# A change to a kernel

A Trainium2 kernel in raw Bass for eight cores. Each change is traced through the code before it is run; then its result is given, and at the end why.

## The inputs

From the reference program:

~~~python
kernel_name = 'mk_decoder_postln_d2_seqx_r8_da4d16'
~~~

The reference program's inputs, by name, type and shape, before any split over the cores:

~~~text
x: float32 [4, 256, 256]
ctx_512: float32 [4, 256, 64]
L0_attn_Wq: float32 [256, 256]
L0_attn_Wk: float32 [256, 256]
L0_attn_Wv: float32 [256, 256]
L0_attn_Wo: float32 [256, 256]
L0_attn_Wg: float32 [256, 256]
L0_attn_v_emb0: float32 [256]
L0_attn_v_emb1: float32 [256]
L0_xattn_Wq: float32 [64, 64]
L0_xattn_Wk: float32 [64, 64]
L0_xattn_gamma_raw: float32 []
L0_ffn_w_gate: float32 [1024, 256]
L0_ffn_w_up: float32 [1024, 256]
L0_ffn_w_down: float32 [256, 1024]
L1_attn_WQ_w: float32 [256, 256]
L1_attn_WQ_b: float32 [256]
L1_attn_WO_w: float32 [256, 256]
L1_attn_WO_b: float32 [256]
L1_attn_WKc_w: float32 [64, 256]
L1_attn_WKu_w: float32 [256, 64]
L1_attn_WVc_w: float32 [64, 256]
L1_attn_WVu_w: float32 [256, 64]
L1_ffn_router_gate: float32 [8, 256]
L1_ffn_expert_gate_up: float32 [8, 256, 256]
L1_ffn_expert_down: float32 [8, 128, 256]
~~~

## The kernel

This version passes the check below. Parts that the changes do not touch are left out, as marked.

~~~python
from contextlib import ExitStack
import numpy as np
import concourse.bass as bass
from concourse import mybir
NCORES = 8
P = 128
B, S, D = 4, 256, 256
TPS = S // P
CH = D // P
HALF = P // 2
DC = 64
H0, D0 = 32, 8
HA, DA = 16, 16
HX, DX, KV = 32, 8, 8
G0 = 4
I0 = 32 // D0
GX = HX // KV
THIRD = 3
# ... lines 19 to 27 left out
MAGIC = 12582912.0
# ... lines 29 to 39 left out
C_KB = C_MAG + 1
C_PERM = C_KB + 1
C_MKQ = C_PERM + P
QCOLS = P + HALF
C_MQK = C_MKQ + QCOLS
NCONST = C_MQK + S
# ... lines 46 to 50 left out
FIRST_COLS = 2 * CH * S
NEAR_COLS = S + 2 * DC + NEARLY
UNITS = CH * G0
NCH = -(-UNITS // THIRD)
# ... lines 55 to 58 left out
def shape_constants(half):
# ... lines 60 to 62 left out
    own = half * HALF + np.arange(HALF)
    order = np.concatenate([own, (1 - half) * HALF + np.arange(HALF)])
    perm = (np.arange(P)[:, None] == order[None, :]).astype(np.float32)
    mkq = np.where(order[:, None] > own[None, :], NEG, 0.0)
    token = np.concatenate([t * P + own for t in range(TPS)])
# ... lines 68 to 71 left out
    centred = h.copy()
    centred[:, 0] = 0.0
    return np.concatenate([
        centred, h, centred, -h, np.tile(np.arange(NE), (P, 1)), np.full((P, 1), MAGIC),
        p % 32 == DA, perm, mkq, np.zeros((P, HALF)), mkq, mqk], 1).astype(np.float32)
# ... lines 77 to 95 left out
def bank(M, i, n=1):
    return M.PS[:, i:i + n, :].rearrange("p a b -> p (a b)")
def norm_stats(M, dve, t, x, tiles, stats):
    nc = M.nc
    for k, tile in enumerate(tiles):
        last = nc.vector.bn_stats(M.ST[:, tile, :], x[:, k, :])
    link(dve, t, last)
    for k, tile in enumerate(tiles):
        last = nc.vector.bn_aggr(M.AG[:, tile, :], M.ST[:, tile, :])
    last.then_inc(stats, 1)
def norm_root(M, pool, t, tiles, stats, n, rooted, eps=EPS):
# ... lines 107 to 109 left out
    pool.wait_ge(stats, n)
    link(pool, t, nc.gpsimd.tensor_scalar(rs, M.AG[:, a:a + k, 1], eps, None, ALU.add))
# ... lines 112 to 115 left out
        last = M.nc.vector.tensor_scalar(out[:, k, :], x[:, k, :], M.AG[:, tile, 0:1], M.RS[:, tile:tile + 1],
                                         ALU.subtract, ALU.mult)
# ... lines 118 to 132 left out
def build_decoder(nc, inp, out):
    ctx = ExitStack()
    with ctx:
        M = Decoder(nc, inp, out)
        def sb(name, shape, dt=F32):
            return ctx.enter_context(nc.sbuf_tensor(name, shape, dt))
        M.CST = sb("CST", [P, NCONST])
        M.HAD = M.CST[:, C_HAD:C_HAD + 4 * P]
        M.NEAR = sb("NEAR", [P, NEAR_COLS])
        M.EARLY = M.NEAR[:, S + 2 * DC:NEAR_COLS]
        M.IDF = M.EARLY[:, E_ID:E_ID + P]
        M.DEC = M.EARLY[:, E_DEC:E_DEC + 2]
        M.IOTA = M.CST[:, C_IOTA:C_IOTA + NE]
        M.MAG = M.CST[:, C_MAG:C_MAG + 1]
        M.IDB = sb("IDB", [P, P], BF16)
        M.MKQ = sb("MKQ", [P, QCOLS], BF16)
        M.MQK = sb("MQK", [P, S], BF16)
        M.X = sb("X", [P, TPS, D])
        M.XO = sb("XO", [P, 1, D])
        M.XP = sb("XP", [P, HX, DX])
        M.TGT = sb("TGT", [P, CH, FF], BF16)
        M.TUT = sb("TUT", [P, CH, FF], BF16)
        M.TDT = sb("TDT", [P, FJ, D], BF16)
        M.SW = sb("SW", [P, 3])
        M.WARM = sb("WARM", [P, 512], BF16)
        M.MHALF = sb("MHALF", [P, 4])
        M.HALF = sb("HALF", [P, 1])
        M.ST = sb("ST", [P, TPS, 6])
        M.AG = sb("AG", [P, TPS, 2])
        M.RS = sb("RS", [P, TPS])
        M.CTX = sb("CTX", [P, TPS, DC])
        M.WQ = sb("WQ", [P, CH, 2 * D])
        M.WO = sb("WO", [P, CH, D])
        M.WCT = sb("WCT", [P, CH, P])
        M.WUT = sb("WUT", [P, 2 * D])
        M.BQ = sb("BQ", [P, HA // G0])
        M.WOB = sb("WOB", [P, D])
        M.WRT = sb("WRT", [P, CH, NE])
        M.GU = sb("GU", [P, NE // 2, CH, 4 * FI])
        M.DN = sb("DN", [P, NE, D])
        M.CS = sb("CS", [P, TPS, KV, SLOTS, DX], BF16)
        M.CR = sb("CR", [P, TPS * KV, DX])
        M.KX = sb("KX", [P, 2, KV // 2, S], BF16)
        M.VX = sb("VX", [P, TPS, KV, 32])
        M.QS = sb("QS", [P, HX, SLOTS, DX], BF16)
        M.PS = ctx.enter_context(nc.psum_tensor("PS", [P, 8, 512], F32))
        M.late_loaded, M.experts_loaded = sems(M, "late_loaded", "experts_loaded")
        M.dve_links, M.pool_links = (Tally(x) for x in sems(M, "dve_links", "pool_links"))
        M.stats, M.rooted = sems(M, "stats", "rooted")
        layer0_and_causal(M)
        cross_and_experts(M)
def layer0_and_causal(M):
    nc, inp = M.nc, M.inp
    NEAR0, NEAR1, FAR = (0, 0), (1, 1), (0, 1)
    STEPS = [(block, o, h) for block in (NEAR0, NEAR1, FAR) for o in range(CH) for h in range(2)]
# ... lines 188 to 191 left out
    with ExitStack() as local:
# ... lines 193 to 196 left out
        FIRST = sb("FIRST", [P, FIRST_COLS])
        XT = FIRST[:, 0:CH * S].rearrange("p (c t) -> p c t", c=CH)
        CW = M.NEAR[:, 0:S + 2 * DC]
        W = {n: sb("W" + n, [P, CH, D]) for n in "kvgo"}
        W["q"] = FIRST[:, CH * S:2 * CH * S].rearrange("p (c n) -> p c n", c=CH)
        EV = sb("EV", [P, 2 * CH])
        GAM = sb("GAM", [P, 6])
        RAW = [sb(f"RAW{k}", [P, 2048]) for k in range(3)]
        QK = sb("QK", [P, 2, CH, S])
        QT, KT = QK[:, 0], QK[:, 1]
        QM = sb("QM", [P, I0, CH, S])
# ... lines 208 to 211 left out
        QG = sb("QG", [P, 2, S])
        SIM = sb("SIM", [P, TPS, S])
        SIG = sb("SIG", [P, TPS, S])
        TK = sb("TK", [P, TPS, S])
# ... lines 216 to 220 left out
        OT = sb("OT", [P, CH, S])
# ... lines 222 to 233 left out
        both = PR[:, 4 * TPS + 2, :, :, :].rearrange("p g i q -> p (g i q)").bitcast(BF16)
# ... lines 235 to 238 left out
        (ld_c, ld_first, ld_near, ld_k, ld_v, ld_gate, ld_o, ld_raw0, ld_raw1, ld_raw2, warm, zeroed, made, ones, ev,
         gam_t, gam, gamma_scale, qg_ps, qg_sb, sim_ps, sim_sb, sig_t, sig_s, q_ps, k_ps, v_ps, g_ps, q_sb, picked_pool, picked_dve, picked_act, k_sb,
         v_sb, g_sb, score0, score1, score2, score3, exped, masked, weighed, cn, cT, normed, nT, o_sb, y_ps, summed_act, summed_dve, total,
         scale_sb, tern_gate, tern_up, tern_d, a_done, aT, signs, mixed, am1, scaled) = sems(M, *(
             "ld_c ld_first ld_near ld_k ld_v ld_gate ld_o ld_raw0 ld_raw1 ld_raw2 warm zeroed made ones ev "
             "gam_t gam gamma_scale qg_ps qg_sb sim_ps sim_sb sig_t sig_s q_ps k_ps v_ps g_ps q_sb picked_pool picked_dve picked_act k_sb "
             "v_sb g_sb score0 score1 score2 score3 exped masked weighed cn cT normed nT o_sb y_ps summed_act summed_dve total "
             "scale_sb tern_gate tern_up tern_d a_done aT signs mixed am1 scaled").split())
        (x_done, xT, xT_sb, yh, r1, r1T, q1T, gu, tanhd, hg, added, subbed, subbed_pool, hT, hT_sb, h2, am2, r2_0, r2_1, r2_last, r2T, q2T_0, q2T_1, q2T_last,
         dn) = sems(M, *(
             "x_done xT xT_sb yh r1 r1T q1T gu tanhd hg added subbed subbed_pool hT hT_sb h2 am2 r2_0 r2_1 r2_last r2T q2T_0 q2T_1 q2T_last "
# ... lines 250 to 254 left out
        attention = Causal(M, ONE=ONE, VM=FIRST[:, :], NMX=W["k"], XT=W["v"], LAT=QG, QT=W["g"], KT=RAW[0][:, 0:FF], PR=floats,
                           CN=RAW[0][:, FF:FF + HF], NT=RAW[0][:, FF + HF:FF + HF + D], OT=RAW[0][:, FF + HF + D:2 * FF],
                           Y=RAW[1][:, 0:D], OWN=RAW[1][:, D:2 * D], RD=RAW[1][:, 2 * D:2 * D + 4 * G0])
# ... lines 258 to 265 left out
        def _(sp):
# ... lines 267 to 273 left out
            sp.dma_start(M.X[:, :, :], inp["x"]).then_inc(ld_o, 16)
            sp.dma_start(W["g"][:, :, :], inp["Wg"]).then_inc(ld_gate, 16)
            sp.dma_start(RAW[2][:, :], inp["down"]).then_inc(ld_raw[2], 16)
            sp.dma_start(M.CST[:, :], inp["const"]).then_inc(ld_c, 16)
            for dst, n in ((M.CTX, "ctx"), (M.WQ, "WQ"), (M.WO, "WO"), (M.WCT, "WC"), (M.WRT, "WR")):
                sp.dma_start(dst[:, :, :], inp[n]).then_inc(M.late_loaded, 16)
            for dst, n in ((M.WUT, "WU"), (M.BQ, "bQ"), (M.WOB, "bO")):
# ... lines 281 to 284 left out
        def _(pe):
# ... lines 286 to 288 left out
            def by_feature(w, at, o, done):
                for c in range(CH):
                    last = nc.tensor.matmul(bank(M, at)[:, 0:S], W[w][:, c, o * P:(o + 1) * P], XT[:, c, :],
                                            start=c == 0, stop=c == CH - 1)
                last.then_inc(done, 1)
            def own_rows(i):
                return slice(DC * i, DC * i + DC)
            pe.wait_ge(ld_first, 16)
            for o in range(CH):
                by_feature("q", o, o, q_ps)
            pe.wait_ge(ld_near, 16)
            for i in range(TPS):
                last = nc.tensor.matmul(bank(M, 4 + i)[:, 0:S], CW[own_rows(i), S:S + 2 * DC], CW[own_rows(i), 0:S],
# ... lines 302 to 306 left out
            for i in range(TPS):
                last = nc.tensor.matmul(bank(M, 4 + i)[:, 0:S], QG[own_rows(i), i, i * P:(i + 1) * P], QG[own_rows(i), 1 - i, :],
# ... lines 309 to 311 left out
            def by_token(w, at, i, done):
                for c in range(CH):
                    last = nc.tensor.matmul(bank(M, at)[:, i * D:(i + 1) * D], XT[:, c, i * P:(i + 1) * P],
                                            W[w][:, c, :], start=c == 0, stop=c == CH - 1)
                last.then_inc(done, 1)
            def scores(s):
                (kt, qt), o, h = STEPS[s]
                for g in (2 * h, 2 * h + 1):
                    rows = slice(32 * g, 32 * g + 32)
                    nc.tensor.matmul(bank(M, 2 * (s % 3) + g % 2), KT[rows, o, kt * P:(kt + 1) * P],
# ... lines 322 to 327 left out
            def weigh(s):
# ... lines 329 to 333 left out
                for g in (2 * h, 2 * h + 1):
                    chunk, m = divmod(o * G0 + g, THIRD)
                    for i in range(I0):
                        last = nc.tensor.matmul(bank(M, 6 + qt)[32 * i:32 * i + 32, chunk * P:(chunk + 1) * P],
                                                VM[:, kt, V_AT[m] + chunk, i, :], PR[:, s, g % 2, i, :],
                                                start=kt == qt and o == 0 and g == 0, stop=o == CH - 1 and g == G0 - 1 and kt == 0)
                last.then_inc(weighed, 1)
            def turn_sums(qt):
                pe.wait_ge(cn, qt + 1)
                for c in range(NCH):
                    last = nc.tensor.transpose(bank(M, 6 + qt)[:, c * P:(c + 1) * P], CN[:, qt, c, :], M.IDF)
                last.then_inc(cT, 1)
            def turn_back(qt):
                pe.wait_ge(normed, qt + 1)
                for c in range(CH):
                    last = nc.tensor.transpose(bank(M, 6 + qt)[:, c * P:(c + 1) * P], NT[:, qt, c * P:(c + 1) * P], M.IDF)
# ... lines 350 to 394 left out
            def graph(i):
                nc.tensor.matmul(bank(M, GRAPH[i])[:, 0:S], M.IDF, SIG[:, i, :], start=True, stop=False)
                for j in range(TPS):
                    last = nc.tensor.matmul(bank(M, GRAPH[i])[:, j * P:(j + 1) * P], SIG[:, j, i * P:(i + 1) * P], M.IDF,
# ... lines 399 to 403 left out
            def turn_tokens(a):
                pe.wait_ge(mixed, a + 1)
                for c in range(CH):
                    last = nc.tensor.transpose(xbank(a)[:, c * P:(c + 1) * P], Y[:, a, c * P:(c + 1) * P], M.IDF)
                last.then_inc(xT, 1)
            def rotate(a):
                pe.wait_ge(xT_sb, a + 1)
# ... lines 411 to 414 left out
            def turn_rounded(a):
                pe.wait_ge(r1, a + 1)
                for c in range(CH):
                    last = nc.tensor.transpose(xbank(a)[:, c * P:(c + 1) * P], R1[a][:, c * P:(c + 1) * P], M.IDF)
# ... lines 419 to 430 left out
            def turn_hidden(a):
# ... lines 432 to 441 left out
                for half in range(2):
                    for j in range(HJ):
                        at = (half * HJ + j) * P
                        last = nc.tensor.transpose(hbank(a, half)[:, j * P:(j + 1) * P], src[:, at:at + P], M.IDF)
# ... lines 446 to 461 left out
            def turn_hidden_rounded(a):
                for half in range(2):
# ... lines 464 to 467 left out
                    for j in range(HJ):
                        at = (half * HJ + j) * P
                        last = nc.tensor.transpose(hbank(a, half)[:, j * P:(j + 1) * P], R2[a][:, at:at + P], M.IDF)
# ... lines 471 to 527 left out
        def _(act):
            act.preload_act_table(ACT.Exp)
            for o in range(CH):
                act.wait_ge(q_ps, o + 1)
                nc.scalar.activation(QT[:, o, :], bank(M, o)[:, 0:S], ACT.Tanh).then_inc(q_sb, 1)
            act.wait_ge(qg_ps, 1)
            nc.scalar.copy(QG[:, :, :], M.PS[:, 4:6, 0:S]).then_inc(qg_sb, 1)
            act.wait_ge(ld_near, 16)
            nc.scalar.activation(QM[:, I0 - 1, :, :], M.PS[:, 0:CH, 0:S], ACT.Tanh,
                                 scale=M.EARLY[:, E_PICK + I0 - 1:E_PICK + I0]).then_inc(picked_act, 1)
            act.wait_ge(k_ps, 1)
            nc.scalar.activation(KT[:, 0, :], bank(M, 6)[:, 0:S], ACT.Tanh).then_inc(k_sb, 1)
            act.wait_ge(sim_ps, 1)
            nc.scalar.copy(SIM[:, :, :], M.PS[:, 4:6, 0:S]).then_inc(sim_sb, 1)
            act.wait_ge(k_ps, CH)
            nc.scalar.activation(KT[:, 1, :], bank(M, 7)[:, 0:S], ACT.Tanh).then_inc(k_sb, 1)
# ... lines 544 to 553 left out
            def exponentials(s):
# ... lines 555 to 558 left out
                bias = M.DEC[:, 0:1] if kt == qt else M.DEC[:, 1:2]
                nc.scalar.activation(PR[:, s, :, :, :].rearrange("p g i q -> p (g i q)"), bank(M, 2 * (s % 3), 2), ACT.Exp,
                                     bias=bias, scale=0.125).then_inc(exped, 1)
            def affine(qt):
                act.wait_ge(nT, qt + 1)
                act.wait_ge(ev, 1)
                for c in range(CH):
                    nc.scalar.activation(OT[:, c, qt * P:(qt + 1) * P], bank(M, 6 + qt)[:, c * P:(c + 1) * P], ACT.Identity,
                                         bias=EV[:, CH + c:CH + c + 1], scale=EV[:, c:c + 1]).then_inc(o_sb, 1)
# ... lines 568 to 574 left out
            def not_under(k, half):
                act.wait_ge(scale_sb, 1)
                nc.scalar.activation(columns(OVER[k], half), columns(RAW[k][:, :], half), ACT.Sign, bias=HALVES[:, k:k + 1]).then_inc(signs, 1)
            def down_not_under():
                act.wait_ge(scale_sb, 2)
                nc.scalar.activation(OVER[2][:, :], RAW[2][:, :], ACT.Sign, bias=HALVES[:, 2:3]).then_inc(signs, 1)
            def tokens(a):
                act.wait_ge(xT, a + 1)
                nc.scalar.copy(FXT[a][:, :, :].rearrange("p c t -> p (c t)"), xbank(a)[:, 0:D]).then_inc(xT_sb, 1)
            def quantised(a):
                act.wait_ge(r1T, a + 1)
                nc.scalar.activation(Q1T[a][:, :, :].rearrange("p c t -> p (c t)"), xbank(a)[:, 0:D], ACT.Copy,
                                     bias=-MAGIC).then_inc(q1T, 1)
# ... lines 588 to 592 left out
            def hidden(a):
                for half in range(2):
                    act.wait_ge(hT, 2 * a + half + 1)
                    nc.scalar.copy(HT[a][:, half * HJ:(half + 1) * HJ, :].rearrange("p j t -> p (j t)"),
                                   hbank(a, half)).then_inc(hT_sb, 1)
            def rounded_hidden(a, half):
                act.wait_ge(am2, a + 1)
                nc.scalar.activation(R2[a][:, half * HF:(half + 1) * HF], hbank(a, half), ACT.Identity, bias=M.MAG,
                                     scale=SC[a][:, 10:11]).then_inc(r2[half], 1)
            def quantised_hidden(a, half):
                act.wait_ge(r2T, 2 * a + half + 1)
                nc.scalar.activation(Q2T[a][:, half * HJ:(half + 1) * HJ, :].rearrange("p j t -> p (j t)"), hbank(a, half), ACT.Copy,
                                     bias=-MAGIC).then_inc(q2T[half], 1)
# ... lines 606 to 613 left out
            nc.scalar.copy(CN[:, 0, :, :].rearrange("p c q -> p (c q)"), bank(M, 6)[:, 0:NCH * P]).then_inc(cn, 1)
# ... lines 615 to 623 left out
            nc.scalar.copy(CN[:, 1, :, :].rearrange("p c q -> p (c q)"), bank(M, 7)[:, 0:NCH * P]).then_inc(cn, 1)
# ... lines 625 to 657 left out
        def total_of(src, dst, first, size, h):
            lo, hi = halves(src, first, size, h)
            return nc.vector.tensor_tensor(halves(dst, first, size, h)[0], lo, hi, ALU.add)
# ... lines 661 to 663 left out
        def _(pool):
# ... lines 665 to 673 left out
            nc.gpsimd.memset(M.HALF[:, :], 0.5)
# ... lines 675 to 687 left out
            for i in range(1):
                nc.gpsimd.tensor_scalar(QM[:, i, :, :].rearrange("p o t -> p (o t)"), QT[:, :, :].rearrange("p o t -> p (o t)"),
# ... lines 690 to 694 left out
            nc.gpsimd.tensor_tensor(term, factor, v0, ALU.add).then_inc(ev, 1)
            pool.wait_ge(gam_t, 1)
            pool.wait_ge(made, 4)
            nc.gpsimd.tensor_scalar(GAM[:, 3:4], GAM[:, 0:1], 0.125, 0.125, ALU.mult, ALU.add)
            link(pool, t, nc.gpsimd.tensor_scalar(GAM[:, 1:2], GAM[:, 0:1], -0.5, 1.5, ALU.mult, ALU.add))
# ... lines 700 to 712 left out
            nc.gpsimd.tensor_scalar(v, v, 1.0, GAM[:, 3:4], ALU.add, ALU.mult).then_inc(sig_s, 1)
# ... lines 714 to 716 left out
            nc.gpsimd.tensor_copy(M.IDB[:, :], M.IDF)
            nc.gpsimd.tensor_copy(M.MKQ[:, :], M.CST[:, C_MKQ:C_MKQ + QCOLS])
            nc.gpsimd.tensor_copy(M.MQK[:, :], M.CST[:, C_MQK:C_MQK + S])
            def scaled_root(a):
                var, rs = VAR[:, a:a + 1], M.RS[:, a:a + 1]
                pool.wait_ge(M.stats, 2 * a + 2)
                link(pool, t, nc.gpsimd.tensor_scalar(var, M.AG[:, a:a + 1, 1], GAM[:, 4:5], None, ALU.add))
# ... lines 724 to 730 left out
            def normalised(a):
                pool.wait_ge(M.rooted, 2 * a + 2)
                nc.gpsimd.tensor_scalar(M.X[:, a, :], Y[:, a, :], M.AG[:, a, 0:1], M.RS[:, a:a + 1], ALU.subtract, ALU.mult).then_inc(x_done, 1)
            norm_root(M, pool, t, [0], M.stats, 1, M.rooted)
# ... lines 735 to 737 left out
            norm_root(M, pool, t, [1], M.stats, 3, M.rooted)
# ... lines 739 to 760 left out
            for a in range(TPS):
                norm_root(M, pool, t, [a], M.stats, 2 * TPS + a + 1, M.rooted)
            attention.gpsimd(pool)
        @block.vector
        def _(dve):
# ... lines 766 to 769 left out
            for i in (1, 2):
                nc.vector.tensor_scalar(QM[:, i, :, :].rearrange("p o t -> p (o t)"), QT[:, :, :].rearrange("p o t -> p (o t)"),
# ... lines 772 to 788 left out
            for k in range(rounds):
                if k == 7:
                    dve.wait_ge(ld_raw[1], 16)
                    nc.vector.tensor_reduce(SUMS[:, 1:2], RAW[1][:, :], AX.X, ALU.add, apply_absolute_value=True).then_inc(summed_dve, 1)
# ... lines 793 to 807 left out
            def attended(i):
                dve.wait_ge(y_ps, i + 1)
                dve.wait_ge(g_sb, i + 1)
                link(dve, t, nc.vector.scalar_tensor_tensor(Y[:, i, :], GT[:, i, :], 1.0, bank(M, 6 + i)[:, D:2 * D], ALU.add, ALU.mult))
                link(dve, t, nc.vector.scalar_tensor_tensor(Y[:, i, :], Y[:, i, :], 0.5, M.X[:, i, :], ALU.mult, ALU.add))
                norm_stats(M, dve, t, Y[:, i:i + 1, :], [i], M.stats)
            def with_graph(i):
                dve.wait_ge(M.rooted, 2 * i + 1)
                dve.wait_ge(aT, i + 1)
                nc.vector.scalar_tensor_tensor(Y[:, i, :], Y[:, i, :], M.RS[:, i:i + 1], bank(M, GRAPH[i])[:, 0:S], ALU.mult, ALU.add).then_inc(mixed, 1)
            def graph_stats(i):
                dve.wait_ge(mixed, i + 1)
                norm_stats(M, dve, t, Y[:, i:i + 1, :], [i], M.stats)
# ... lines 821 to 835 left out
            def quantise(a):
# ... lines 837 to 841 left out
                link(dve, t, nc.vector.tensor_reduce(s[:, 0:1], y, AX.X, ALU.max, apply_absolute_value=True))
# ... lines 843 to 845 left out
                nc.vector.tensor_scalar(R1[a][:, :], y, s[:, 2:3], M.MAG, ALU.mult, ALU.add).then_inc(r1, 1)
# ... lines 847 to 877 left out
            def quantise_hidden(a):
                s = SC[a]
                dve.wait_ge(h2, 2 * a + 1)
                link(dve, t, nc.vector.tensor_reduce(s[:, 7:8], hbank(a, 0), AX.X, ALU.max, apply_absolute_value=True))
# ... lines 882 to 885 left out
                link(dve, t, nc.vector.tensor_reduce(s[:, 12:13], hbank(a, 1), AX.X, ALU.max, apply_absolute_value=True))
# ... lines 887 to 893 left out
            def rounded_hidden(a):
                dve.wait_ge(am2, a + 1)
                nc.vector.tensor_scalar(R2[a][:, HF:FF], hbank(a, 1), SC[a][:, 10:11], M.MAG, ALU.mult, ALU.add).then_inc(r2_last, 1)
# ... lines 897 to 900 left out
            def residual(a):
                dve.wait_ge(dn, a + 1)
                dve.wait_ge(x_done, a + 1)
                link(dve, t, nc.vector.scalar_tensor_tensor(Z[a][:, 0, :], xbank(a)[:, 0:D], SC[a][:, 11:12], M.X[:, a, :],
                                                            ALU.mult, ALU.add))
                norm_stats(M, dve, t, Z[a], [a], M.stats)
            def normalised(a):
                norm_apply(M, dve, Z[a], M.X[:, a:a + 1, :], [a], M.rooted, 2 * TPS + a + 1).then_inc(attention.x_ready, 1)
# ... lines 909 to 918 left out
            with_graph(1)
            graph_stats(1)
            ternary(1, 1, M.TUT, 4, tern_up)
            product(0, 0)
            quantise(1)
            first_sum(0, 0)
            product(0, 1)
            first_sum(0, 1)
            second_sum(0, 0, 1)
            first_difference(0)
            second_sum(0, 1, 2)
            second_difference(0)
            product(1, 0)
            product(1, 1)
            first_sum(1, 0)
            first_sum(1, 1)
            first_difference(1)
            second_sum(1, 0, ADDED + 1)
            second_sum(1, 1, ADDED + 2)
            second_difference(1)
            scale(2, 3, xbank(0)[:, 0:1], 2)
            last_difference(1)
            last_sum(1)
            quantise_hidden(0)
            down_ternary(0)
            quantise_hidden(1)
            rounded_hidden(1)
            down_ternary(1)
            down_scale(0)
            down_scale(1)
            quantised_hidden(1)
            residual(0)
            residual(1)
            normalised(0)
            normalised(1)
            attention.vector(dve)
class Causal:
    NG = HA // G0
    HEAD = 32
    AT_MAX = DA
    def __init__(self, M, ONE, VM, NMX, XT, LAT, QT, KT, PR, CN, NT, OT, Y, OWN, RD):
        NG, HEAD = self.NG, self.HEAD
        self.M, self.ONE = M, ONE
        self.VM = VM.rearrange("p (k h w) -> p k h w", k=TPS, w=HEAD)
        self.NMX = NMX[:, :, :].rearrange("p c n -> p (c n)").rearrange("p (n r w) -> p n r w", n=NG, w=HEAD)
        self.XT = XT
        self.LAT = LAT[:, :, :].rearrange("p k t -> p (k t)")[:, 0:S]
        self.QT = QT[:, :, :].rearrange("p c n -> p (c n)").rearrange("p (n q) -> p n q", q=P)
        self.KT = KT.rearrange("p (n k) -> p n k", k=S)
        self.PR = PR.rearrange("p (a r k q) -> p a r k q", a=2, r=G0, q=QCOLS)
        self.CN = CN.rearrange("p (a k q) -> p a k q", a=2, q=P)
        self.NT, self.Y, self.OWN = NT, Y.rearrange("p (k d) -> p k d", k=1), OWN
        self.OT = OT.rearrange("p (c t) -> p c t", t=P)
        self.RD = RD.rearrange("p (a h) -> p a h", a=2)
        (self.x_ready, self.made, self.xT, self.xT_sb, self.own, self.own_sb, self.lat, self.lat_sb, self.q_ps, self.q_sb0, self.q_sb1,
         self.k_ps, self.k_sb0, self.k_sb1, self.v_ps, self.v_sb, s_0, s_1, s_2, s_3, self.mx, self.mT, self.mT_sb, self.ex, self.pv, self.cn,
         self.oT, self.normed, self.nT, self.o_sb, self.y_ps, self.cs, self.cT, self.kx) = sems(M, *(
             "x_ready made xT xT_sb own own_sb lat lat_sb q_ps q_sb0 q_sb1 "
             "k_ps k_sb0 k_sb1 v_ps v_sb s_0 s_1 s_2 s_3 mx mT mT_sb ex pv cn "
             "oT normed nT o_sb y_ps cs cT kx").split())
        self.score = (s_0, s_1, s_2, s_3)
    def turn_context(self, pe):
        M, nc = self.M, self.M.nc
        pe.wait_ge(self.cs, 1)
        for j in range(KV // 2):
            for kt in range(TPS):
                last = nc.tensor.transpose(bank(M, 2).bitcast(BF16)[:, (j * TPS + kt) * P:(j * TPS + kt + 1) * P],
                                           M.CS[:, kt, 2 * j:2 * j + 2, :, :].rearrange("p h s d -> p (h s d)"), M.IDB[:, :])
        last.then_inc(self.cT, 1)
    def tensor(self, pe):
        M, nc = self.M, self.M.nc
        HEAD, NG = self.HEAD, self.NG
        XT, LAT, QT, KT = self.XT, self.LAT, self.QT, self.KT
        perm = M.CST[:, C_PERM:C_PERM + P]
        mask = M.MQK[:, :].rearrange("p (a k) -> p a k", a=1).broadcast_to([P, 2, S])
        def keep_clock(n):
            for _ in range(n):
                nc.tensor.matmul(bank(M, 5), M.WARM[:, 0:P], M.WARM[:, :], start=True, stop=True)
        def first_mask(at):
            nc.tensor.matmul(bank(M, at), M.IDB[:, :], mask, start=True, stop=False)
# ... lines 999 to 1021 stand in the diff
                             start=True, stop=True).then_inc(self.k_ps, 1)
# ... lines 1023 to 1031 stand in the diff
                if k:
                    last.then_inc(self.score[r], 1)
        for r in (0, 1, 3):
# ... lines 1035 to 1062 stand in the diff
            pe.wait_ge(self.mx, 2 * (pair + 1))
            for k in range(2):
                last = nc.tensor.transpose(bank(M, 4 * pair)[:, k * P:(k + 1) * P],
                                           self.NMX[:, 2 * pair + k, :, :].rearrange("p r w -> p (r w)"), M.IDF)
            last.then_inc(self.mT, 1)
        def second_pass(pair):
            mask = M.MKQ[:, :].rearrange("p (a q) -> p a q", a=1).broadcast_to([P, 2, QCOLS])
            for r in (1, 2, 3, 0):
                if not r:
                    pe.wait_ge(self.mT_sb, pair + 1)
                nc.tensor.matmul(bank(M, 4 * pair + r)[:, 0:2 * QCOLS], M.IDB[:, :], mask, start=True, stop=False)
            for k in range(2):
                n = 2 * pair + k
                for kt in range(TPS):
                    for r in range(G0):
                        rows = slice(HEAD * r, HEAD * r + HEAD)
                        at = k * QCOLS + (P if kt else 0)
                        last = nc.tensor.matmul(bank(M, 4 * pair + r)[:, at:at + (HALF if kt else P)],
                                                KT[rows, n, kt * P:(kt + 1) * P], QT[rows, n, kt * HALF:P],
                                                start=False, stop=k == 1 and kt == 1)
                        if k and kt:
                            last.then_inc(self.score[r], 1)
        def weigh(pair):
            pe.wait_ge(self.ex, 2 * (pair + 1))
            for k in range(2):
                n = 2 * pair + k
                for kt in range(TPS):
                    for r in range(G0):
                        at = P if kt else 0
                        last = nc.tensor.matmul(bank(M, pair)[HEAD * r:HEAD * r + HEAD, k * P + kt * HALF:(k + 1) * P],
                                                self.VM[:, kt, n * G0 + r, :], self.PR[:, pair, r, k, at:at + (HALF if kt else P)],
                                                start=not k and not kt, stop=k == 1 and kt == 1)
            last.then_inc(self.pv, 1)
        def turn_sums(pair):
            pe.wait_ge(self.cn, pair + 1)
            for k in range(2):
                last = nc.tensor.transpose(bank(M, 2 + pair)[:, k * P:(k + 1) * P], self.CN[:, pair, k, :], M.IDF)
            last.then_inc(self.oT, 1)
        def turn_back(pair):
            pe.wait_ge(self.normed, pair + 1)
            nc.tensor.transpose(bank(M, 2 + pair)[:, 0:P], self.NT[:, pair * P:(pair + 1) * P], M.IDF).then_inc(self.nT, 1)
        turn_maxima(0)
        pe.wait_ge(self.v_sb, TPS)
        first_mask(7)
        pe.wait_ge(self.q_sb1, 2)
        first_mask(4)
        first_scores(1, 0)
        first_scores(1, 1)
        second_pass(0)
        turn_maxima(1)
# ... lines 1113 to 1118 stand in the diff
        turn_sums(1)
        pe.wait_ge(self.o_sb, 1)
        pe.wait_ge(self.ex, 3)
        nc.tensor.matmul(bank(M, 4)[:, 0:D], self.OT[:, 0, :], M.WO[:, 0, :], start=True, stop=False)
        turn_back(1)
        pe.wait_ge(self.o_sb, 2)
        nc.tensor.matmul(bank(M, 4)[:, 0:D], self.OT[:, 1, :], M.WO[:, 1, :], start=False, stop=True).then_inc(self.y_ps, 1)
    def take_context(self, act):
        M, nc = self.M, self.M.nc
        act.wait_ge(self.cT, 1)
        for half in range(2):
            rows = slice(DC * half, DC * half + DC)
            nc.scalar.copy(M.KX[rows, half, :, :].rearrange("p j t -> p (j t)"), bank(M, 2).bitcast(BF16)[rows, :]).then_inc(self.kx, 1)
    def scalar(self, act):
        M, nc = self.M, self.M.nc
# ... lines 1134 to 1152 stand in the diff
        act.wait_ge(self.made, 1)
        for kt in range(TPS):
            nc.scalar.copy(self.VM[:, kt, :, 0:DA], bank(M, 7)[:, kt * D:(kt + 1) * D].rearrange("p (h d) -> p h d", d=DA)).then_inc(self.v_sb, 1)
        def exponentials(pair, two):
            for r in (2 * two, 2 * two + 1):
                act.wait_ge(self.score[r], 2 + pair + 1)
            nc.scalar.activation(self.PR[:, pair, 2 * two:2 * two + 2, :, :].rearrange("p r k q -> p r (k q)"),
                                 M.PS[:, 4 * pair + 2 * two:4 * pair + 2 * two + 2, 0:2 * QCOLS], ACT.Exp,
                                 scale=DA ** -0.5).then_inc(self.ex, 1)
        def outputs(pair):
            act.wait_ge(self.nT, pair + 1)
            nc.scalar.copy(self.OT[:, pair, :], bank(M, 2 + pair)[:, 0:P]).then_inc(self.o_sb, 1)
        for pair in range(2):
            for two in range(2):
                exponentials(pair, two)
        outputs(0)
        outputs(1)
    def context_parts(self, pool):
        M, nc = self.M, self.M.nc
        t = M.pool_links
        pool.wait_ge(M.late_loaded, 16 * 8)
        src = M.CTX[:, :, :].rearrange("p k (h d) -> p (k h) d", d=DX)
        rest = M.CR[:, :, :]
        def slot(s):
            return M.CS[:, :, :, s, :].rearrange("p k h d -> p (k h) d")
        link(pool, t, nc.gpsimd.tensor_copy(slot(0), src))
        nc.gpsimd.tensor_copy(slot(3), slot(0))
        nc.gpsimd.tensor_copy(slot(5), slot(0))
        link(pool, t, nc.gpsimd.tensor_tensor(rest, src, slot(0), ALU.subtract))
        link(pool, t, nc.gpsimd.tensor_copy(slot(1), rest))
        nc.gpsimd.tensor_copy(slot(4), slot(1))
        link(pool, t, nc.gpsimd.tensor_tensor(rest, rest, slot(1), ALU.subtract))
        nc.gpsimd.tensor_copy(slot(2), rest).then_inc(self.cs, 1)
    def prepare(self, pool):
        M, nc = self.M, self.M.nc
        t = M.pool_links
        link(pool, t, nc.gpsimd.memset(self.VM[:, :, :, :].rearrange("p k h w -> p (k h w)"), 0.0))
        nc.gpsimd.memset(self.VM[:, :, :, DA], 1.0).then_inc(self.made, 1)
        nc.gpsimd.memset(self.NMX[:, :, :, :].rearrange("p n r w -> p (n r w)"), 0.0).then_inc(self.made, 1)
        for m in range(THIRD):
            nc.gpsimd.tensor_copy(M.VX[:, :, m::THIRD, DX * m:DX * m + DX],
                                  M.CTX[:, :, :].rearrange("p k (h d) -> p k h d", d=DX)[:, :, m::THIRD, :])
    def gpsimd(self, pool):
        norm_root(self.M, pool, self.M.pool_links, [0], self.M.stats, NORMS_BEFORE + 1, self.M.rooted)
    def vector(self, dve):
# ... lines 1198 to 1207 stand in the diff
                dve.wait_ge(self.score[r], pair + 1)
            nc.vector.tensor_reduce(NMX[:, 2 * pair:2 * pair + 2, 2 * two:2 * two + 2, self.AT_MAX].rearrange("p n r -> p r n"),
                                    M.PS[:, 4 * pair + 2 * two:4 * pair + 2 * two + 2, :].rearrange("p r (n k) -> p r n k", n=2),
                                    AX.X, ALU.max, negate=True).then_inc(self.mx, 1)
        def with_maxima(pair):
            dve.wait_ge(self.mT, pair + 1)
            if pair:
                dve.wait_ge(self.q_sb1, 2)
            else:
                dve.wait_ge(self.q_sb0, 2)
            q = QT[:, 2 * pair:2 * pair + 2, :].rearrange("p n q -> p (n q)")
            nc.vector.tensor_tensor(q, q, bank(M, 4 * pair)[:, 0:2 * P], ALU.add).then_inc(self.mT_sb, 1)
        def take_sums(pair):
            dve.wait_ge(self.pv, pair + 1)
            nc.vector.tensor_copy(self.CN[:, pair, :, :].rearrange("p k q -> p (k q)"), bank(M, pair)[:, 0:2 * P]).then_inc(self.cn, 1)
        def normalise(pair):
            dve.wait_ge(self.oT, pair + 1)
            rows = bank(M, 2 + pair)[:, 0:2 * P].rearrange("p (h w) -> p h w", w=self.HEAD)
            link(dve, t, nc.vector.reciprocal(self.RD[:, pair, :], rows[:, :, DA]))
            nc.vector.tensor_tensor(self.NT[:, pair * P:(pair + 1) * P].rearrange("p (h d) -> p h d", d=DA), rows[:, :, 0:DA],
                                    self.RD[:, pair, :].rearrange("p (h d) -> p h d", d=1).broadcast_to([P, 2 * G0, DA]),
# ... lines 1229 to 1235 stand in the diff
        maxima(1, 0)
# ... lines 1237 to 1242 stand in the diff
        Y = self.Y
        dve.wait_ge(self.y_ps, 1)
        dve.wait_ge(self.own_sb, 1)
        link(dve, t, nc.vector.tensor_tensor(Y[:, 0, :], bank(M, 4)[:, 0:D], self.OWN, ALU.add))
        norm_stats(M, dve, t, Y, [0], M.stats)
        dve.wait_ge(M.rooted, NORMS_BEFORE + 1)
        xp = M.XP[:, :, :].rearrange("p (j g k) d -> p j g k d", g=GX, k=2)
        y = Y[:, 0, :].rearrange("p (j k g d) -> p j k g d", k=2, g=GX, d=DX)
        for k in range(2):
            nc.vector.tensor_scalar(xp[:, :, :, k, :], y[:, :, k, :, :], M.AG[:, 0, 0:1], M.RS[:, 0:1],
                                    ALU.subtract, ALU.mult)
        nc.vector.tensor_scalar(M.XO[:, 0, :], Y[:, 0, :], M.AG[:, 0, 0:1], M.RS[:, 0:1], ALU.subtract, ALU.mult)
def cross_and_experts(M):
    nc, inp = M.nc, M.inp
    PAIRS = KV // 2
    STEPS = KV
    LOGITS, TURNED, DOWN, EXPERTS = 0, 1, 1, 2
    TAKEN = 3.0e38
    NCH = -(-STEPS // THIRD)
    with ExitStack() as local:
        def sb(name, shape, dt=F32):
            return local.enter_context(nc.sbuf_tensor("x_" + name, shape, dt))
        CN = sb("CN", [P, NCH, P])
        KX, VX, QS = M.KX, M.VX, M.QS
        QR = sb("QR", [P, HX, DX])
        Q1 = sb("Q1", [P, PAIRS, GX, P], BF16)
        Q2 = sb("Q2", [P, PAIRS, GX, P], BF16)
        NM = sb("NM", [P, HX])
        PR = [sb(f"PR{i}", [P, TPS, GX, P]) for i in range(3)]
        RD = sb("RD", [P, NCH, GX, THIRD])
        Y = sb("Y", [P, 1, D])
        XE = sb("XE", [P, 1, D])
        XT = sb("XT", [P, CH, P])
        NEG_ID = sb("NEG_ID", [P, P])
        HRS, RS2 = sb("HRS", [P, 1]), sb("RS2", [P, 1])
        LG, PB, REP, WC = sb("LG", [P, NE]), sb("PB", [P, NE]), sb("REP", [P, NE]), sb("WC", [P, NE])
        TOP, TWO = sb("TOP", [P, 8]), sb("TWO", [P, 8])
        RW = sb("RW", [P, 4])
        TG = sb("TG", [P, NE, FI])
        HH = sb("HH", [P, NE, FI])
        HT = sb("HT", [P, NE, P])
        ACC = [sb(f"ACC{i}", [P, 1, D]) for i in range(2)]
        (qs, qT, q_sb, mx, mx_read, ns, qT2, q2_sb, q2_last, sc, ex, pv, o_sb, oT, x_done, xT,
         xT_sb, logit, lg, ed, gu, tanhd, hh, hT, hT_sb, down, two, final, stored) = sems(M, *(
             "qs qT q_sb mx mx_read ns qT2 q2_sb q2_last sc ex pv o_sb oT x_done xT "
             "xT_sb logit lg ed gu tanhd hh hT hT_sb down two final stored").split())
        block = local.enter_context(nc.Block())
        def score_bank(n):
            return 4 if n < STEPS - 2 else 2 * (n % 2)
        @block.sync
        def _(sp):
            sp.wait_ge(final, 1)
            sp.dma_start(M.out, ACC[0][:, 0, :]).then_inc(stored, 16)
            sp.wait_ge(stored, 16)
        @block.tensor
        def _(pe):
            def turn_queries(j, at, done):
                for g in range(GX):
                    pair = QS[:, 2 * (j * GX + g):2 * (j * GX + g) + 2, :, :].rearrange("p h s d -> p (h s d)")
                    last = nc.tensor.transpose(bank(M, at).bitcast(BF16)[:, g * P:(g + 1) * P], pair, M.IDB[:, :])
                last.then_inc(done, 1)
            def first_pass(n):
                j, half = n // 2, n % 2
                if n >= 2:
                    pe.wait_ge(mx_read, n - 1)
                for g in range(GX):
                    out = bank(M, 2 * (n % 2) + g // 2)
                    last = nc.tensor.matmul(out[:, (g % 2) * S:(g % 2 + 1) * S], Q1[:, j, g, :], KX[:, half, j, :],
                                            start=True, stop=True)
                last.then_inc(mx, 1)
            def second_pass(n):
                j, half = n // 2, n % 2
                if j < PAIRS - 1:
                    pe.wait_ge(q2_sb, j + 1)
                else:
                    pe.wait_ge(q2_last, 1)
                for kt in range(TPS):
                    if 0 < n < STEPS - 2:
                        pe.wait_ge(ex, TPS * (n - 1) + kt + 1)
                    nc.tensor.matmul(bank(M, score_bank(n) + kt), KX[:, half, j, kt * P:(kt + 1) * P],
                                     Q2[:, j, :, :].rearrange("p g q -> p (g q)"), start=True, stop=True).then_inc(sc, 1)
            def weigh(n):
                p, chunk, m = PR[n % 3], n // THIRD, n % THIRD
                for kt in range(TPS):
                    pe.wait_ge(ex, TPS * n + kt + 1)
# ... lines 1328 to 1365 left out
            for c in range(NCH):
                last = nc.tensor.transpose(bank(M, 0)[:, c * P:(c + 1) * P], CN[:, c, :], M.IDF)
# ... lines 1368 to 1373 left out
            for c in range(CH):
                nc.tensor.matmul(bank(M, TURNED)[:, c * P:(c + 1) * P], Y[:, 0, c * P:(c + 1) * P], M.IDF, start=not c, stop=False)
            pe.wait_ge(two, 2)
            pe.wait_ge(M.stats, NORMS_BEFORE + 2)
# ... lines 1378 to 1382 left out
            pe.wait_ge(xT_sb, 1)
            pe.wait_ge(M.late_loaded, 16 * 8)
            for c in range(CH):
                last = nc.tensor.matmul(bank(M, LOGITS)[:, 0:NE], XT[:, c, :], M.WRT[:, c, :], start=c == 0, stop=c == CH - 1)
            last.then_inc(logit, 1)
            pe.wait_ge(M.experts_loaded, 32)
            for b in range(NE // 2):
                for c in range(CH):
                    last = nc.tensor.matmul(bank(M, EXPERTS + b), XT[:, c, :], M.GU[:, b, c, :], start=c == 0, stop=c == CH - 1)
                last.then_inc(gu, 1)
            def turn_hidden(b):
                pe.wait_ge(hh, b + 1)
                for i in range(2):
                    last = nc.tensor.transpose(bank(M, EXPERTS + b)[:, i * P:(i + 1) * P], HH[:, 2 * b + i, :], M.IDF)
# ... lines 1397 to 1408 left out
        def _(act):
            for j in range(PAIRS):
                act.wait_ge(qT, j + 1)
                nc.scalar.copy(Q1[:, j, :, :].rearrange("p g q -> p (g q)"),
                               bank(M, 6 + j % 2).bitcast(BF16)[:, 0:GX * P]).then_inc(q_sb, 1)
            def exponentials(n):
                if n >= 3:
                    act.wait_ge(pv, n - 2)
                for kt in range(TPS):
                    act.wait_ge(sc, TPS * n + kt + 1)
                    nc.scalar.activation(PR[n % 3][:, kt, :, :].rearrange("p g q -> p (g q)"), bank(M, score_bank(n) + kt), ACT.Exp,
                                         scale=DX ** -0.5).then_inc(ex, 1)
            for j in range(PAIRS):
                if j:
                    exponentials(2 * j - 1)
                if j < PAIRS - 1:
                    act.wait_ge(qT2, j + 1)
                    nc.scalar.copy(Q2[:, j, :, :].rearrange("p g q -> p (g q)"),
# ... lines 1427 to 1430 left out
            nc.scalar.copy(XT[:, :, :].rearrange("p c t -> p (c t)"), bank(M, TURNED)[:, 0:D]).then_inc(xT_sb, 1)
# ... lines 1432 to 1439 left out
            def turned(b):
                act.wait_ge(hT, b + 1)
                nc.scalar.copy(HT[:, 2 * b:2 * b + 2, :].rearrange("p e t -> p (e t)"), bank(M, EXPERTS + b)[:, 0:2 * P]).then_inc(hT_sb, 1)
# ... lines 1443 to 1449 left out
        def _(pool):
            t = M.pool_links
            nc.gpsimd.memset(TWO[:, :], LOWEST).then_inc(two, 1)
            nc.gpsimd.tensor_scalar(NEG_ID[:, :], M.IDF, -1.0, None, ALU.mult).then_inc(two, 1)
            norm_root(M, pool, t, [0], M.stats, NORMS_BEFORE + 2, M.rooted)
# ... lines 1455 to 1458 left out
            norm_root(M, pool, t, [0], M.stats, NORMS_BEFORE + 3, M.rooted)
        @block.vector
        def _(dve):
            t = M.dve_links
            for k in range(2):
                heads = slice(k * HX // 2, (k + 1) * HX // 2)
                split(M, dve, t, M.XP[:, heads, :], QR[:, heads, :],
                      lambda s: QS[:, heads, s, :], Q_SLOTS, qs)
            for n in range(STEPS):
                dve.wait_ge(mx, n + 1)
                nc.vector.tensor_reduce(NM[:, n // 2 * 2 * GX + n % 2:(n // 2 + 1) * 2 * GX:2], bank(M, 2 * (n % 2), 2).rearrange("p (g k) -> p g k", g=GX),
                                        AX.X, ALU.max, negate=True).then_inc(mx_read, 1)
# ... lines 1471 to 1485 left out
            heads = [min(THIRD, STEPS - THIRD * c) for c in range(NCH)]
            for c, nh in enumerate(heads):
                last = nc.vector.reciprocal(RD[:, c, :, 0:nh], rows[:, c, :, THIRD * DX:THIRD * DX + nh])
            link(dve, t, last)
            for c, nh in enumerate(heads):
# ... lines 1491 to 1496 left out
            nc.vector.tensor_tensor(Y[:, 0, :], Y[:, 0, :], M.XO[:, 0, :], ALU.add).then_inc(o_sb, 1)
            dve.wait_ge(o_sb, 2)
            norm_stats(M, dve, t, Y, [0], M.stats)
# ... lines 1500 to 1510 left out
            def share():
                link(dve, t, nc.vector.tensor_reduce(RW[:, 1:2], WC[:, :], AX.X, ALU.add))
# ... lines 1513 to 1516 left out
            def hidden(b):
# ... lines 1518 to 1520 left out
                link(dve, t, nc.vector.scalar_tensor_tensor(tg, tg, 1.0, both[:, 0:2 * FI], ALU.add, ALU.mult))
# ... lines 1522 to 1532 left out
            link(dve, t, nc.vector.scalar_tensor_tensor(ACC[1][:, 0, :], bank(M, DOWN)[:, 0:D], RW[:, 0:1], XE[:, 0, :], ALU.mult, ALU.add))
            norm_stats(M, dve, t, ACC[1], [0], M.stats)
# ... lines 1535 to 1539 left out
def kernel(**inputs):
# ... lines 1541 to 1543 left out
    def by_head(w):
        heads = w.reshape(HA, DA, *w.shape[1:])
        return np.pad(heads, ((0, 0), (0, 32 - DA)) + ((0, 0),) * (w.ndim - 1)).reshape(2 * D, *w.shape[1:])
    shared = {
# ... lines 1548 to 1551 left out
        "WQ": chunks(by_head(a["L1_attn_WQ_w"]).T), "WO": chunks(a["L1_attn_WO_w"].T),
        "WC": chunks(np.concatenate([a["L1_attn_WKc_w"], a["L1_attn_WVc_w"]]).T),
        "WU": np.concatenate([by_head(a["L1_attn_WKu_w"]).T, np.pad(a["L1_attn_WVu_w"].T, ((0, 0), (0, D)))]),
        "bQ": by_head(a["L1_attn_WQ_b"]).reshape(HA // G0, P).T, "bO": np.tile(a["L1_attn_WO_b"][None, :], (P, 1)),
# ... lines 1556 to 1561 left out
    for core in range(NCORES):
        b, half = core // TPS, core % TPS
        first = np.concatenate([flat(a["x"][b].T), flat(a["L0_attn_Wq"].T)], 1)
        both = [a["L0_xattn_Wq"].T, a["L0_xattn_Wk"].T]
# ... lines 1566 to 1568 left out
        own = {"first": first, "near": near, "x": chunks(a["x"][b]), "ctx": chunks(a["ctx_512"][b]), "const": shape_constants(half)}
        maps.append({"in_" + n: v for n, v in (shared | own).items()})
# ... lines 1571 to 1575 left out
    rows = np.stack([r.results[core]["out"] for core in range(NCORES)]).reshape(B, 2, TPS, HALF, D)
    return np.ascontiguousarray(rows.transpose(0, 2, 1, 3, 4).reshape(B, S, D))
~~~

## The check

Each version is built for the chip and then run in the instruction-level simulator with its race detector on. The run must end, and the outputs must be finite and agree with the reference within bounds. A version can fail by a data race, a semaphore race, a deadlock, NaN or inf, wrong values, a read of memory that it has not written, or a refusal by the build. The simulator fills memory that was never written with NaN and refuses most reads of bytes that still belong to an earlier tile.

## Change 1, to the kernel above

~~~diff
--- before.py
+++ after.py
@@ -999,23 +999,25 @@
         def turn_tokens(i):
             pe.wait_ge(self.x_ready, i + 1)
             for c in range(CH):
-                last = nc.tensor.matmul(bank(M, 6 + i)[:, c * P:(c + 1) * P], M.X[:, i, c * P:(c + 1) * P], perm, start=True, stop=True)
+                last = nc.tensor.matmul(bank(M, 5 + 2 * i)[:, c * P:(c + 1) * P], M.X[:, i, c * P:(c + 1) * P], perm, start=True, stop=True)
             last.then_inc(self.xT, 1)
-        def own_rows(i):
-            nc.tensor.matmul(bank(M, 5)[HALF * i:HALF * i + HALF, 0:D], M.CST[:, C_PERM:C_PERM + HALF], M.X[:, i, :],
-                             start=True, stop=True).then_inc(self.own, 1)
+        def own_rows():
+            pe.wait_ge(self.ex, 3)
+            for c in range(CH):
+                for i in range(TPS):
+                    last = nc.tensor.matmul(bank(M, 5)[HALF * i:HALF * i + HALF, c * P:(c + 1) * P], XT[:, c, i * P:i * P + HALF], M.IDF,
+                                            start=True, stop=True)
+            last.then_inc(self.own, 1)
         def latents(i):
             pe.wait_ge(self.xT_sb, i + 1)
             for c in range(CH):
-                last = nc.tensor.matmul(bank(M, 6 + i)[:, D:D + P], M.WCT[:, c, :], XT[:, c, i * P:(i + 1) * P],
+                last = nc.tensor.matmul(bank(M, 5 + 2 * i)[:, D:D + P], M.WCT[:, c, :], XT[:, c, i * P:(i + 1) * P],
                                         start=c == 0, stop=c == CH - 1)
             last.then_inc(self.lat, 1)
-        def queries(pair):
-            for n in (2 * pair, 2 * pair + 1):
-                for c in range(CH):
-                    own = XT[:, c, :].rearrange("p (i t) -> p i t", i=TPS)[:, :, 0:HALF]
-                    last = nc.tensor.matmul(bank(M, 4)[:, n * P:(n + 1) * P], M.WQ[:, c, n * P:(n + 1) * P], own,
-                                            start=c == 0, stop=c == CH - 1)
+        def queries(n):
+            for c in range(CH):
+                own = XT[:, c, :].rearrange("p (i t) -> p i t", i=TPS)[:, :, 0:HALF]
+                last = nc.tensor.matmul(bank(M, 4)[:, n * P:(n + 1) * P], M.WQ[:, c, n * P:(n + 1) * P], own, start=c == 0, stop=c == CH - 1)
             last.then_inc(self.q_ps, 1)
         def keys(n, at, first):
             nc.tensor.matmul(bank(M, at)[:, first:first + S], M.WUT[0:DC, n * P:(n + 1) * P], LAT[0:DC, 0:S],
@@ -1023,9 +1025,9 @@
         def values(kt):
             nc.tensor.matmul(bank(M, 7)[:, kt * D:(kt + 1) * D], LAT[DC:P, kt * P:(kt + 1) * P], M.WUT[DC:P, 0:D],
                              start=True, stop=True).then_inc(self.v_ps, 1)
-        def first_scores(pair, k):
+        def first_scores(pair, k, heads=range(G0)):
             n = 2 * pair + k
-            for r in range(G0):
+            for r in heads:
                 rows = slice(HEAD * r, HEAD * r + HEAD)
                 last = nc.tensor.matmul(bank(M, 4 * pair + r)[:, k * S:(k + 1) * S], QT[rows, n, :], KT[rows, n, :],
                                         start=False, stop=k == 1)
@@ -1035,28 +1037,29 @@
             first_mask(r)
         pe.wait_ge(self.kx, 2)
         first_mask(2)
+        pe.wait_ge(M.stats, 2 * TPS + 1)
+        first_mask(6)
         pe.wait_ge(M.late_loaded, 16 * 8)
         turn_tokens(0)
-        own_rows(0)
         turn_tokens(1)
         latents(0)
         latents(1)
-        own_rows(1)
         queries(0)
-        pe.wait_ge(self.own_sb, 1)
         pe.wait_ge(self.lat_sb, TPS)
         keys(0, 5, 0)
-        keys(1, 6, 0)
-        pe.wait_ge(self.q_sb0, 2)
+        keys(1, 7, 0)
+        pe.wait_ge(self.q_sb0, 1)
+        queries(1)
         pe.wait_ge(self.k_sb0, 1)
         first_scores(0, 0)
         pe.wait_ge(self.k_sb1, 1)
+        pe.wait_ge(self.q_sb0, 2)
         first_scores(0, 1)
         for n in range(2):
             keys(2 + n, 5, n * S)
             values(n)
-        queries(1)
-        first_mask(6)
+        queries(2)
+        queries(3)
         pe.wait_ge(self.k_sb1, 2)
         first_mask(5)
         def turn_maxima(pair):
@@ -1113,6 +1116,7 @@
         second_pass(1)
         pe.wait_ge(self.made, 1)
         weigh(0)
+        own_rows()
         turn_sums(0)
         weigh(1)
         turn_back(0)
@@ -1134,19 +1138,18 @@
         one = M.CST[:, C_KB:C_KB + 1]
         def turned(i):
             act.wait_ge(self.xT, i + 1)
-            nc.scalar.copy(self.XT[:, :, i * P:(i + 1) * P], bank(M, 6 + i)[:, 0:D].rearrange("p (c t) -> p c t", c=CH)).then_inc(self.xT_sb, 1)
+            nc.scalar.copy(self.XT[:, :, i * P:(i + 1) * P], bank(M, 5 + 2 * i)[:, 0:D].rearrange("p (c t) -> p c t", c=CH)).then_inc(self.xT_sb, 1)
         def latents(i):
             act.wait_ge(self.lat, i + 1)
-            nc.scalar.copy(self.LAT[:, i * P:(i + 1) * P], bank(M, 6 + i)[:, D:D + P]).then_inc(self.lat_sb, 1)
+            nc.scalar.copy(self.LAT[:, i * P:(i + 1) * P], bank(M, 5 + 2 * i)[:, D:D + P]).then_inc(self.lat_sb, 1)
         turned(0)
         turned(1)
         latents(0)
         latents(1)
         act.wait_ge(self.q_ps, 1)
-        for n in range(2):
-            nc.scalar.activation(self.QT[:, n, :], bank(M, 4)[:, n * P:(n + 1) * P], ACT.Identity, bias=M.BQ[:, n:n + 1]).then_inc(self.q_sb0, 1)
+        nc.scalar.activation(self.QT[:, 0, :], bank(M, 4)[:, 0:P], ACT.Identity, bias=M.BQ[:, 0:1]).then_inc(self.q_sb0, 1)
         act.wait_ge(self.k_ps, 2)
-        nc.scalar.activation(self.KT[:, 1, :], bank(M, 6)[:, 0:S], ACT.Identity, bias=one).then_inc(self.k_sb1, 1)
+        nc.scalar.activation(self.KT[:, 1, :], bank(M, 7)[:, 0:S], ACT.Identity, bias=one).then_inc(self.k_sb1, 1)
         act.wait_ge(self.k_ps, 4)
         nc.scalar.activation(self.KT[:, 2:4, :].rearrange("p n k -> p (n k)"), bank(M, 5), ACT.Identity, bias=one).then_inc(self.k_sb1, 1)
         act.wait_ge(self.v_ps, TPS)
@@ -1198,10 +1201,10 @@
         M, nc = self.M, self.M.nc
         t = M.dve_links
         NMX, QT = self.NMX, self.QT
-        dve.wait_ge(self.own, TPS)
-        nc.vector.tensor_tensor(self.OWN, bank(M, 5)[:, 0:D], M.WOB[:, :], ALU.add).then_inc(self.own_sb, 1)
         dve.wait_ge(self.k_ps, 1)
         nc.vector.tensor_scalar(self.KT[:, 0, :], bank(M, 5)[:, 0:S], M.CST[:, C_KB:C_KB + 1], None, ALU.add).then_inc(self.k_sb0, 1)
+        dve.wait_ge(self.q_ps, 2)
+        nc.vector.tensor_scalar(QT[:, 1, :], bank(M, 4)[:, P:2 * P], M.BQ[:, 1:2], None, ALU.add).then_inc(self.q_sb0, 1)
         dve.wait_ge(self.made, 2)
         def maxima(pair, two):
             for r in (2 * two, 2 * two + 1):
@@ -1229,7 +1232,7 @@
                                     ALU.mult).then_inc(self.normed, 1)
         maxima(0, 0)
         maxima(0, 1)
-        dve.wait_ge(self.q_ps, 2)
+        dve.wait_ge(self.q_ps, 4)
         for n in range(2, 4):
             nc.vector.tensor_scalar(QT[:, n, :], bank(M, 4)[:, n * P:(n + 1) * P], M.BQ[:, n:n + 1], None, ALU.add).then_inc(self.q_sb1, 1)
         with_maxima(0)
@@ -1237,6 +1240,8 @@
         maxima(1, 1)
         with_maxima(1)
         take_sums(0)
+        dve.wait_ge(self.own, 1)
+        nc.vector.tensor_tensor(self.OWN, bank(M, 5)[:, 0:D], M.WOB[:, :], ALU.add).then_inc(self.own_sb, 1)
         normalise(0)
         take_sums(1)
         normalise(1)
~~~

### Trace

1. The diff, hunk by hunk.
 - `turn_tokens`: `bank(M, 6 + i)` becomes `5 + 2 * i`, so banks 5 and 7.
 - `own_rows`: one late call, waits `ex` 3, multiplies `XT` by `M.IDF` into bank 5, one `own` increment.
 - `latents`: banks 5 and 7, columns 256:384.
 - `queries(n)`: one `n` per call, four `q_ps` increments.
 - `first_scores`: a `heads` argument with the old range as default.
 - Main PE sequence: `first_mask(6)` early behind `M.stats` 5; `keys(1, 7, 0)`; `queries(1)` behind `q_sb0` 1; `queries(2)`, `queries(3)` later; PE's `own_sb` wait removed.
 - ACT: copies follow the banks; it makes only `QT[:, 0]`; `KT[:, 1]` comes from bank 7.
 - DVE: makes `QT[:, 1]`; waits `q_ps` 4 rather than 2; the `OWN` add moves after `take_sums(0)`.

2. Early `first_mask(6)`. With TPS = 2 the wait is `M.stats` >= 5. The pool waits give the count: `2 * a + 2` reaches 4 for the first layer's norms, and `norm_root(..., 2 * TPS + a + 1, ...)` pairs 5 with `residual(0)`. Every increment comes from DVE in its own order, so 5 means `residual(0)` has read `xbank(0)`. Could another engine still be reading bank 6? `residual(1)` reads `xbank(1)` later. The definition of `xbank` is left out. The replaced code wrote bank 6 from `turn_tokens(0)` behind `x_ready` 1 and bank 7 from `turn_tokens(1)` behind `x_ready` 2. No printed line shows `xbank(1)` to be bank 6. Hidden-bank readers feed the down products, which precede `dn` on PE, so they are finished. Nothing printed gives a conflict, though this point rests partly on an unseen line.

3. Does the bank 6 mask survive until `first_scores(1, k)` adds with `start=False`? Between them PE writes banks 5, 7, 4, 0 to 3, then 5 and 7 again. No printed matmul touches bank 6, and ACT no longer reads it. The Trainium skill's PSUM page says a starting matmul clears bits only in its own bank, so the bits stay set in bank 6.

4. Banks 5 and 7 at the head. `turn_tokens(0)` writes bank 5 after `x_ready` 1, the point at which the old `own_rows(0)` wrote it. `turn_tokens(1)` writes bank 7 while ACT reads bank 5. `latents(0)` waits `xT_sb` 1 before returning to bank 5, while ACT may be reading 7. `latents(1)` waits `xT_sb` 2. Before `keys(0, 5, 0)` and `keys(1, 7, 0)` PE waits `lat_sb` 2, so both latent copies are complete. DVE may read bank 5 while `keys(1)` writes bank 7; the banks differ.

5. Bank 4 and the queries. `queries(0)` raises `q_ps` to 1; ACT reads columns 0:128 and raises `q_sb0` to 1. PE waits for that before `queries(1)` writes 128:256. DVE waits `q_ps` 2, reads those columns, and raises `q_sb0` to 2. PE waits `q_sb0` 2 before `first_scores(0, 1)`, hence before `queries(2)` and `queries(3)`. Thus each read closes before the next write. DVE then waits `q_ps` 4 and produces `QT[:, 2]` and `QT[:, 3]`; PE's `q_sb1` 2 precedes `first_mask(4)`.

6. Can two engines' increments of `q_sb0` satisfy the wrong wait? DVE's needs `q_ps` 2, which needs PE past `q_sb0` >= 1, which only ACT's increment can supply. The order is forced, 1 then 2. `with_maxima(0)` waits 2, which also covers DVE rereading its own `QT[:, 1]` write.

7. Operands of the new DVE add: one PSUM tensor, a [P, 1] SBUF scalar `M.BQ[:, 1:2]`, SBUF output. `BQ` is among the eight late loads; PE waited 128 before the queries, and `q_ps` carries that to DVE. Legal and written.

8. Next loop. `keys(2, 5, 0)` follows `k_sb0` 1, so DVE's bank 5 read is done. `values(0)` writes bank 7 after `k_sb1` 1, so ACT's `KT[:, 1]` read of it is done. `keys(3, 5, 256)` and `values(1)` use the other halves; none of these accumulates across calls, and a start leaves data in place. ACT waits `k_ps` 4 and reads bank 5; `first_mask(5)` waits `k_sb1` 2. `first_mask(7)` waits `v_sb` 2. All closed.

9. `own_rows`, values. `turn_tokens` gives XT[f, c, i*128+q] = X[order[q], i, c*128+f], and `order` begins with the 64 own tokens. The new product is out[64i+t, c*128+f] = XT[f, c, i*128+t], the own token t of block i: the same rows as before. Four matmuls, (c, i) = (0,0), (0,1), (1,0), (1,1), with K = 128, M = 64, N = 128, output partitions from 0 or 64. Each starts and stops alone, so cleared bits lose nothing. `XT` is `W["v"]`, with no printed later writer in this class.

10. `own_rows`, bank 5. DVE's `maxima(1, 0)` read ended before `second_pass(1)` through `mx` 4. ACT's `exponentials(1, 0)` reads banks 4 and 5 and raises `ex` to 3, which PE waits for. `exponentials(1, 1)` reads 6 and 7. DVE reads bank 5 only after `own` 1, incremented on the last matmul; the Trainium skill's TensorE page says matmuls complete in program order. Afterwards PE writes banks 1, 2 and 4, so losing PE's `own_sb` wait exposes nothing.

11. Deadlock question. `ex` 3 needs `score[0]` and `score[1]` at 4, from `second_pass(1)`, already issued; that needs `mT_sb` 2 from `with_maxima(1)`, before `take_sums(0)` on DVE. DVE blocks on `own` 1 only after `cn` 1 and while PE needs nothing further from it. At the head, ACT's `q_ps` 1 is supplied before PE waits `lat_sb`, and `lat_sb` precedes it on ACT. No cycle. The final `own_sb` 1 is met before `Y` adds `OWN`.

12. Weighing: every changed bank handover has a wait, semaphore counts match, and the own rows are algebraically identical. The riskiest access is early `first_mask(6)`, held by `pe.wait_ge(M.stats, 2 * TPS + 1)`, with the `xbank` map unseen. The forecast is a pass.

Verdict before the run: it passes the check (chance of passing: 86 in 100).

### Result

The version passed the check.

## Why change 1 passed

A near version failed with a data race:

~~~text
PsumBankConflict: PSUM bank conflict (core 0): PE WRITE(PS) and the earlier DVE READ(PS) both use PSUM bank 6, partitions 0-31, and nothing orders them: the earlier instruction is DVE instruction #121 and engine PE is only synchronized with DVE instructions through #120.
[cut]
~~~

From that version to this one:

~~~diff
--- before.py
+++ after.py
@@ -1034,8 +1034,10 @@
                 if k:
                     last.then_inc(self.score[r], 1)
-        for r in (0, 1, 3, 6):
+        for r in (0, 1, 3):
             first_mask(r)
         pe.wait_ge(self.kx, 2)
         first_mask(2)
+        pe.wait_ge(M.stats, 2 * TPS + 1)
+        first_mask(6)
         pe.wait_ge(M.late_loaded, 16 * 8)
         turn_tokens(0)
~~~

The place most easily broken is the early `first_mask(6)`, a PE write to bank 6 before any wait on `x_ready`. It is kept right by `pe.wait_ge(M.stats, 2 * TPS + 1)`, that is 5.

The code gives the count. `attended` and `graph_stats` raise `M.stats` once per block, four in all. `residual(0)` makes it 5, because its `norm_stats` follows the linked `scalar_tensor_tensor` that reads `xbank(0)` on the same engine.

The near version put 6 into `for r in (0, 1, 3, 6)`, with no such wait. Its message names the PE write and DVE read #121 in bank 6, with PE synchronized only through #120. #121 is likely the `residual(0)` read, since `quantised_hidden(1)` stands just before it. The definition of `xbank` and PE's earlier waits are left out.

The rule comes from the message and the Trainium skill's PSUM page: two engines must not use one bank and quadrant unordered.

The kernel before the change first wrote bank 6 in this phase in `turn_tokens(0)`, after `x_ready` 1. `normalised(0)` follows both residuals, so that order was safe.

The trace in hindsight. Step 2 decided it: `M.stats` 5 puts `residual(0)`'s read before `first_mask(6)`. It rested partly on the left-out `xbank`; the pass, with the near message, settles for the checker that no bank 6 read remains unordered after that wait.

Step 10 has one false phrase: "Afterwards PE writes banks 1, 2 and 4". `turn_sums(1)` and `turn_back(1)` also write bank 3, so the banks are 1, 2, 3 and 4. Bank 5 is still absent, so the conclusion stands.

The other counts recheck: `q_ps` 4, `q_sb0` 2, `ex` 3, `score` 4, `mx` 4. Behaviour on a chip was not run.

To carry over. When a PE write to a PSUM bank is hoisted above the wait that used to precede it, find the last reader of that bank in the earlier phase and check that the new wait's count is reached only after that read.
